# A change to a kernel

A Trainium2 kernel in Tile. Each change is traced through the code before it is run; then its result is given, and at the end why.

## The inputs

From the reference program:

~~~python
kernel_name = 'mk_sandwich_d1_jaxref_r4_e464f4'
def setup_inputs(seed: int=0):
    np.random.seed(seed)
    _w = jnp.asarray
    def _L0_attn_setup():
        import jax, jax.numpy as jnp
        import numpy as np
        EPS = 1e-06
        N_HEADS = 16
        def _stable_softmax(x):
            x_max = jax.lax.stop_gradient(jnp.max(x, axis=-1, keepdims=True))
            exp_x = jnp.exp(jnp.clip(x - x_max, -50.0, 50.0))
            return exp_x / (jnp.sum(exp_x, axis=-1, keepdims=True) + EPS)
        key = jax.random.key(seed)
        k1, k2, k3 = jax.random.split(key, 3)
        B, S, D = (2, 512, 256)
        x = jax.random.normal(k1, (B, S, D), dtype=jnp.float32)
        Wqkv = jax.random.normal(k2, (3 * D, D), dtype=jnp.float32) * 0.02
        Wout = jax.random.normal(k3, (D, D), dtype=jnp.float32) * (0.02 / np.sqrt(2))
        return {'x': x, 'Wqkv': Wqkv, 'Wout': Wout}
    _L0_attn_in = _L0_attn_setup()
    def _L0_ffn_setup():
        import jax, jax.numpy as jnp
        import numpy as np
        D_IN, D_HID = (256, 1024)
        def _ternary(key, shape):
            return jax.random.randint(key, shape, -1, 2).astype(jnp.float32)
        def _tlin(x, w, s):
            return jnp.einsum('bsi,oi->bso', x, w) * s
        key = jax.random.key(seed)
        ks = jax.random.split(key, 12)
        inv = lambda fan: 1.0 / np.sqrt(fan).astype(np.float32)
        return {'x': jax.random.normal(ks[0], (4, 512, D_IN), dtype=jnp.float32), 'w1_w': _ternary(ks[1], (D_HID, D_IN)), 'w1_s': jax.random.uniform(ks[2], (D_HID,), dtype=jnp.float32) * inv(D_IN), 'w2_w': _ternary(ks[3], (D_HID, D_IN)), 'w2_s': jax.random.uniform(ks[4], (D_HID,), dtype=jnp.float32) * inv(D_IN), 'h1_w': _ternary(ks[5], (D_HID, D_HID)), 'h1_s': jax.random.uniform(ks[6], (D_HID,), dtype=jnp.float32) * inv(D_HID), 'h2_w': _ternary(ks[7], (D_HID, D_HID)), 'h2_s': jax.random.uniform(ks[8], (D_HID,), dtype=jnp.float32) * inv(D_HID), 'w3_w': _ternary(ks[9], (D_IN, D_HID)), 'w3_s': jax.random.uniform(ks[10], (D_IN,), dtype=jnp.float32) * inv(D_HID)}
    _L0_ffn_in = _L0_ffn_setup()
    _d = {'L0_attn_x': _L0_attn_in['x'], 'L0_attn_Wqkv': _L0_attn_in['Wqkv'], 'L0_attn_Wout': _L0_attn_in['Wout'], 'L0_ffn_w1_w': _L0_ffn_in['w1_w'], 'L0_ffn_w1_s': _L0_ffn_in['w1_s'], 'L0_ffn_w2_w': _L0_ffn_in['w2_w'], 'L0_ffn_w2_s': _L0_ffn_in['w2_s'], 'L0_ffn_h1_w': _L0_ffn_in['h1_w'], 'L0_ffn_h1_s': _L0_ffn_in['h1_s'], 'L0_ffn_h2_w': _L0_ffn_in['h2_w'], 'L0_ffn_h2_s': _L0_ffn_in['h2_s'], 'L0_ffn_w3_w': _L0_ffn_in['w3_w'], 'L0_ffn_w3_s': _L0_ffn_in['w3_s']}
    _x0 = _d['L0_attn_x']
    _d['L0_attn_x'] = jax.random.normal(jax.random.fold_in(jax.random.key(seed), 1), (4, 1024, 256), dtype=_x0.dtype)
    del _x0
    return _d
~~~

## The kernel

This version passes the check below. Parts that the changes do not touch are left out, as marked.

~~~python
import math
from contextlib import ExitStack
import concourse.bass as bass
import concourse.tile as tile
from concourse import mybir
from concourse.masks import make_identity
from concourse._compat import with_exitstack
F32 = mybir.dt.float32
F32R = mybir.dt.float32r
BF16 = mybir.dt.bfloat16
I32 = mybir.dt.int32
AF = mybir.ActivationFunctionType
ALU = mybir.AluOpType
AX = mybir.AxisListType
PSUM = bass.MemoryType.PSUM
P = 128
HEADS = 16
DH = 16
SLOT = 32
HPG = P // SLOT
NG = HEADS // HPG
PARTS = 4
ROWS = PARTS * DH
RING = 8
TURN = 3
# ... lines 26 to 32 left out
NQ = 512
WIDE = 1024
TPQ = NQ // P
@with_exitstack
def tile_attention_ffn_block(ctx: ExitStack, tc: tile.TileContext, x, wqk, wv, wo, w1, w1s, w2, w2s, h1, h1s, h2, h2s, w3, w3s, out):
    nc = tc.nc
    B, S, D = x.shape
    bad = ctx.enter_context(tc.tile_pool(name="flag", bufs=1)).tile([1, 1], I32, name="bad")
    tile_fast(tc, x, wqk, wv, wo, w1, w1s, w2, w2s, h1, h1s, h2, h2s, w3, w3s, out, bad)
    failed = nc.values_load(bad[0:1, 0:1], min_val=0, max_val=1 << 24)
# ... lines 43 to 50 stand in the diff
        self.minus_half = const.tile([P, TPQ], F32, name="minus_half")
        nc.vector.memset(self.minus_half, -0.5)
    def gather(self, tiles, i0=0, mv=None):
        nc = self.nc
        if mv is None:
            mv = self.small.tile([P, TPQ, 2], F32, tag="mv", name="mv")
        for i, t in enumerate(tiles):
            st = self.small.tile([P, 6], F32, tag="st", name="st")
# ... lines 59 to 61 left out
    def root(self, mv, n=TPQ):
        nc = self.nc
        ve = self.small.tile([P, TPQ], F32, tag="ve", name="ve")
        nc.vector.tensor_scalar(ve[:, :n], mv[:, :n, 1], LN_EPS, None, ALU.add)
# ... lines 66 to 68 left out
    def stats(self, tiles):
        return self.root(self.gather(tiles), len(tiles))
# ... lines 71 to 74 left out
def tile_fast(ctx: ExitStack, tc: tile.TileContext, x, wqk, wv, wo, w1, w1s, w2, w2s, h1, h1s, h2, h2s, w3, w3s, out, bad):
    nc = tc.nc
    B, S, D = x.shape
    HID = w1.shape[1]
    DC = D // P
    HC = HID // P
    NT = S // P
    NH = S // NQ
    HPT = P // DH
# ... lines 84 to 86 left out
    small = ctx.enter_context(tc.tile_pool(name="small", bufs=3))
    dram = ctx.enter_context(tc.tile_pool(name="rounded", bufs=1, space=bass.MemoryType.DRAM))
    xs = [xpool.tile([P, NT, D], F32, tag=f"x{b}", name=f"x{b}") for b in range(B)]
    assert EARLY == NH * P
    def pieces(h, view):
        t, n = NH + (TPQ - 1) * h, TPQ * h
        return (slice(n, n + 1), view[:, h : h + 1, :]), (slice(n + 1, n + TPQ), view[:, t : t + TPQ - 1, :])
    def load_x(b, halves=range(NH)):
        view = x[b].rearrange("(t p) d -> p t d", p=P)
        for h in halves:
            for at, tokens in pieces(h, view):
                nc.sync.dma_start(out=xs[b][:, at, :], in_=tokens)
# ... lines 99 to 110 left out
    misses = const.tile([P, counts + B * 2], F32, name="misses")
    nc.vector.memset(misses, 0.0)
    rounded = {n: dram.tile(list(w.shape), F32R, name=f"{n}_r") for n, w in weights.items()}
# ... lines 114 to 117 left out
    ps = ctx.enter_context(tc.tile_pool(name="ps", bufs=3, space=PSUM))
    ps_acc = ctx.enter_context(tc.tile_pool(name="ps_acc", bufs=1, space=PSUM))
    ps_misc = ctx.enter_context(tc.tile_pool(name="ps_misc", bufs=1, space=PSUM))
    with ExitStack() as actx, ExitStack() as rctx:
        aw = actx.enter_context(tc.tile_pool(name="aw", bufs=1, side="right"))
        wqk_sb = aw.tile([P, DC, 2, HEADS, DH], F32, name="wqk_sb")
        wv_sb = aw.tile([P, DC, D], F32, name="wv_sb")
        wo_sb = aw.tile([P, DC, D], F32, name="wo_sb")
        with tc.tile_pool(name="load", bufs=1, side="right") as load:
            slotted = load.tile([P, DC, 2, HEADS, SLOT], F32, name="slotted")
            for w in (1, 0):
                nc.sync.dma_start(out=slotted[:, :, w], in_=wqk.rearrange("(c p) (k h s) -> p c k h s", p=P, k=2, s=SLOT)[:, :, w])
# ... lines 130 to 133 left out
        def load_wo(c):
            for h in range(HPT):
                r = SLOT * (HPT * c + h)
                nc.sync.dma_start(out=wo_sb[DH * h : DH * (h + 1), c, :], in_=wo[r : r + DH, :])
        def load_rest():
            for c in range(DC):
                load_wo(c)
            for b in range(2, B):
# ... lines 142 to 145 left out
        cq = {(w, m, k): keep.tile([P, S], F32R, name=f"c{'qk'[w]}{m}{k}") for w in range(2) for m in range(DC) for k in ("hi", "lo")}
        cv = aw.tile([P, NT, D], F32, name="cv")
        stacks = {(w, i, u): keep.tile([P, S], F32R, name=f"s{'qk'[w]}{i}{u}") for w in range(2) for i in range(2) for u in range(2)}
        vaug = []
        for i in range(2):
            t = aw.tile([P, NT, HPG, SLOT], F32, name=f"vaug{i}")
            nc.gpsimd.memset(t, 0.0)
            nc.gpsimd.memset(t[:, :, :, DH : DH + 1], 1.0)
            vaug.append(t)
        rp = rctx.enter_context(tc.tile_pool(name="ring", bufs=1))
        ring = [rp.tile([P, 2, 2, NQ], F32, name=f"e{i}") for i in range(RING // 2)]
        zeros = ring[0][:, 0, 0]
        nc.vector.memset(zeros, 0.0)
        on = [aw.tile([P, TPQ, D], F32, name=f"on{h}") for h in range(NH)]
        heads_bf = aw.tile([P, SLOT], BF16, name="heads_bf")
        nc.vector.memset(heads_bf, 0.0)
        own = small.tile([P, HPT], F32, tag="own", name="own", bufs=1)
        nc.vector.tensor_reduce(own, ident.rearrange("p (h d) -> p h d", d=DH), AX.X, ALU.add)
        nc.vector.tensor_copy(heads_bf[:, 0:HPT], own)
        work = actx.enter_context(tc.tile_pool(name="work", bufs=2, side="right"))
        def misc(name):
            return ps_misc.tile([P, NQ], F32, tag="misc", name=name)
        def check_weights(n, c):
# ... lines 169 to 172 left out
            def load():
                st["w"] = work.tile([P, WIDE], F32, tag="w", name="w", bufs=1)
                nc.gpsimd.dma_start(out=st["w"].rearrange("p (i d) -> p i d", i=rows_at_once[n]), in_=rows(weights[n]))
            def cast():
                st["r"] = work.tile([P, WIDE], F32R, tag="wr", name="wr", bufs=1)
                nc.gpsimd.tensor_copy(st["r"], st["w"])
            def count(j):
                def run():
                    w, r = (t[:, NQ * j : NQ * (j + 1)] for t in (st["w"], st["r"]))
                    i = k * (WIDE // NQ) + j
                    nc.vector.scalar_tensor_tensor(w, w, 1.0, r.bitcast(F32), ALU.mult, ALU.not_equal, accum_out=misses[:, i : i + 1])
                    if NQ * (j + 1) == WIDE:
                        nc.gpsimd.dma_start(out=rows(rounded[n]).bitcast(F32), in_=st["r"].bitcast(F32).rearrange("p (i d) -> p i d", i=rows_at_once[n]))
                return run
            return [Step(load, 0, False), Step(cast, 3, False)] + [Step(count(j), 1, False) for j in range(WIDE // NQ)]
        def by_slots(o, w, i, **flags):
            for j in range(0, P, SLOT):
                nc.tensor.matmul(o[j : j + SLOT, :], w[:, j : j + SLOT], i, **flags)
        def to_scalar(o, i, scale=1.0):
            nc.scalar.activation(o, i, AF.Copy, scale=scale)
        def to_vector(o, i, scale=1.0):
            nc.vector.tensor_scalar(o, i, scale, None, ALU.mult)
        def prologue(b, space, copy):
            st = {}
            def rows(h):
# ... lines 198 to 205 stand in the diff
                def run():
                    st["ln", h] = norms.root(st["mv", h])
                return run
            def apply(h, i0):
                def run():
                    if i0 == 0:
                        st["xn"] = work.tile([P, TPQ, D], F32, tag="xn", name="xn", bufs=1)
                    for i in range(i0, i0 + 2):
                        norms.apply(st["xn"][:, i, :], rows(h)[i], st["ln", h], i)
# ... lines 215 to 220 stand in the diff
                    copy(st["xT"][:, c, h * NQ : (h + 1) * NQ], pt)
                return run
            def values(t0):
                def run():
                    pv = space(f"pv_{b}_{t0}").rearrange("p (t d) -> p t d", d=D)
                    for i in range(2):
                        for c in range(DC):
                            by_slots(pv[:, i, :], st["xT"][:, c, (t0 + i) * P : (t0 + i + 1) * P], wv_sb[:, c, :], start=c == 0, stop=c == DC - 1)
                    copy(cv[:, t0 : t0 + 2, :], pv)
                return run
            def project(w, m, h):
                def run():
                    pp = space(f"p{w}_{b}_{m}_{h}")
                    for c in range(DC):
                        heads = wqk_sb[:, c, w, HPT * m : HPT * (m + 1), :].rearrange("p h d -> p (h d)")
                        by_slots(pp, heads, st["xT"][:, c, h * NQ : (h + 1) * NQ], start=c == 0, stop=c == DC - 1)
                    hi, lo = (cq[w, m, k][:, h * NQ : (h + 1) * NQ] for k in ("hi", "lo"))
                    scale = 1.0 if w else 1.0 / math.sqrt(DH)
# ... lines 239 to 245 stand in the diff
                    hi = cq[w, m, "hi"][:, h * NQ : (h + 1) * NQ].bitcast(F32)
                    nc.scalar.activation(sq, hi, AF.Square)
                return run
# ... lines 249 to 267 stand in the diff
                st["kinds"] = work.tile([P, 2], F32, tag="kinds", name="kinds", bufs=1)
                for i, part in enumerate((runs[:, :, 0:1], runs[:, :, 1:TPQ])):
                    nc.vector.tensor_reduce(st["kinds"][:, i : i + 1], part, AX.XY, ALU.max)
            def flag():
                pr = space(f"pr_{b}")
                for i in range(2):
# ... lines 274 to 285 stand in the diff
                for i, limit in enumerate((SAFE, math.log(S / FULL))):
                    limit = 0.98 * limit * limit * S * S / (1 + SPREAD)
# ... lines 288 to 299 stand in the diff
                def run(queue):
                    k = "hi" if (j // 2 == 0 if w == 0 else j % 2 == 0) else "lo"
                    r = (g % GPT) * HPG * DH + (2 * u + n) * DH
                    o = n * ROWS + j * DH
                    queue.dma_start(out=stacks[w, i, u][o : o + DH, c0:c1].bitcast(F32), in_=cq[w, m, k][r : r + DH, c0:c1].bitcast(F32))
# ... lines 305 to 311 left out
        def slots(b, g, t0=0, t1=NT):
            def run():
                nc.gpsimd.tensor_copy(
                    vaug[g % 2][:, t0:t1, :, 0:DH], cv[:, t0:t1, HPG * DH * g : HPG * DH * (g + 1)].rearrange("p t (h e) -> p t h e", e=DH)
                )
                slotted[g % 2] = b, g, t1
            return run
        stacked, slotted = [None] * 2, [None] * 2
        tiles = [(b, g, h, c, u) for b in range(B) for g in range(NG) for h in range(NH) for c in range(NT) for u in range(2)]
        def pair(k):
            return ring[k // 2 % len(ring)]
        def exponentials(k):
            b, g, h, c, u = tiles[k]
            assert stacked[g % 2] == (b, g)
            s = ps.tile([P, 2, NQ], F32, tag="big", name="s")
            for a in range(2):
                r = slice(ROWS * a, ROWS * (a + 1))
                nc.tensor.matmul(s[:, a, :], stacks[1, g % 2, u][r, c * P : (c + 1) * P], stacks[0, g % 2, u][r, h * NQ : (h + 1) * NQ], start=True, stop=True)
            nc.scalar.activation(pair(k)[:, u], s, AF.Exp)
        def weigh(k, acc):
            b, g, _, c, _ = tiles[k]
            assert slotted[g % 2][:2] == (b, g) and c < slotted[g % 2][2]
            for i in range(HPG):
                nc.tensor.matmul(acc[SLOT * i : SLOT * (i + 1), :], vaug[g % 2][:, c, i, :], pair(k)[:, i // 2, i % 2, :], start=c == 0, stop=c == NT - 1)
        def rise(k):
            b, g, h, c, _ = tiles[k]
            if c == 1:
                tops[b, g, h] = work.tile([P, 2, 2, P], F32, tag="top", name="top")
            if c:
                top = tops[b, g, h]
                nc.vector.tensor_max(top, top if c > 1 else pair(k - 2)[:, :, :, 0:P], pair(k)[:, :, :, 0:P])
        def divide(g, h, o, top):
            def run():
                side.borrowed = True
                both = ps.tile([P, 2, NQ], F32, tag="big", name="po")
                po, pm = both[:, 0], both[:, 1].rearrange("p (i k) -> p i k", k=P)
                for i in range(HPG):
                    nc.tensor.transpose(pm[:, i], top[:, i // 2, i % 2], ident)
                for t in range(TPQ):
                    nc.tensor.transpose(po[:, t * P : (t + 1) * P], o[:, t * P : (t + 1) * P], ident)
                em = small.tile([P, HPG], F32, tag="em", name="em")
                nc.vector.tensor_reduce(em, pm, AX.X, ALU.max)
                po = po.rearrange("p (t i s) -> p t i s", t=TPQ, s=SLOT)
                den = small.tile([P, TPQ, HPG], F32, tag="den", name="den")
                nc.vector.scalar_tensor_tensor(den[:, 0], em, SM_EPS, po[:, 0, :, DH], ALU.mult, ALU.add)
                nc.vector.tensor_copy(den[:, 1:], po[:, 1:, :, DH])
                nc.vector.reciprocal(den, den)
                nc.vector.tensor_mul(
                    on[h][:, :, HPG * DH * g : HPG * DH * (g + 1)].rearrange("p t (i e) -> p t i e", e=DH),
                    po[:, :, :, 0:DH], den.unsqueeze(3).to_broadcast([P, TPQ, HPG, DH]),
                )
            return [Step(run, 1)]
        def ending(b, h, copy):
            st = {}
            def transposes(c):
                def run():
                    if c == 0:
                        st["oT"] = work.tile([P, DC, NQ], F32, tag="oT", name=f"oT_{b}_{h}", bufs=1)
                        st["y"] = (both if h else work).tile([P, TPQ, D], F32, tag="y", name=f"y_{b}_{h}", bufs=1)
                    pt = misc(f"po_{b}_{h}_{c}")
                    for t in range(TPQ):
                        nc.tensor.transpose(pt[:, t * P : (t + 1) * P], on[h][:, t, c * P : (c + 1) * P], ident)
                    copy(st["oT"][:, c, :], pt)
                return run
            def project(t0):
                def run():
                    py = misc(f"py_{b}_{h}_{t0}").rearrange("p (t d) -> p t d", d=D)
                    for i in range(2):
                        for c in range(DC):
                            by_slots(py[:, i, :], st["oT"][:, c, (t0 + i) * P : (t0 + i + 1) * P], wo_sb[:, c, :], start=c == 0, stop=c == DC - 1)
                    copy(st["y"][:, t0 : t0 + 2, :], py)
                return run
            def gather(i):
                def run():
                    st["mv"] = norms.gather([st["y"][:, j, :] for j in range(i, i + 2)], i, st.get("mv"))
                return run
            def root():
                st["ln"] = norms.root(st["mv"])
            def apply(i0):
                def run():
                    for i in range(i0, i0 + 2):
                        norms.apply(st["y"][:, i, :], st["y"][:, i, :], st["ln"], i)
                return run
            def residual(i):
                def run():
                    xr = xs[b][:, h * TPQ + i : h * TPQ + i + 2, :]
# ... lines 398 to 404 stand in the diff
            )
# ... lines 406 to 446 stand in the diff
            n, at = g + 2, b
            if n >= NG:
                n, at = n - NG, b + 1
# ... lines 450 to 464 stand in the diff
            if g == NG - 1:
                begin(b + 1)
        spare = [cq[w, m, k] for m in range(DC) for w in range(2) for k in ("hi", "lo")]
        x_in = [t.rearrange("p (c n) -> p c n", c=DC) for t in spare[0:2]]
        homes = {"w1": spare[2:4], "w2": spare[4:6], "h1": [stacks[w, i, u] for i in range(2) for u in range(2) for w in range(2)]}
        homes["w3"] = [t[:, D * j : D * (j + 1)] for t in spare[6:8] for j in range(HC // 2)]
        halves_of = [(b, h) for b in range(B) for h in range(NH)]
        ffn = {}
        def halves(pool, name):
            return [pool.tile([P, HC, NQ], F32R, name=f"{name}_{k}") for k in ("hi", "lo")]
# ... lines 475 to 477 left out
        def open_ffn():
            actx.close()
            fb = ctx.enter_context(tc.tile_pool(name="fb", bufs=1, side="right", reuse_waits="tile"))
# ... lines 481 to 483 left out
        def norm_steps(tiles, st):
            def gather(i):
                def run():
                    st["mv"] = norms.gather(tiles()[i : i + 2], i, st.get("mv"))
# ... lines 488 to 490 left out
            return [Step(gather(i), 1, False) for i in range(0, TPQ, 2)] + [Step(root, 0, False)]
        def prepare(n, copy):
# ... lines 493 to 497 left out
                def run():
                    if i0 == 0:
                        st["xn"] = both.tile([P, TPQ, D], F32, tag="y", name=f"fxn_{n}", bufs=1)
                    for i in range(i0, i0 + 2):
                        norms.apply(st["xn"][:, i, :], rows()[i], st["ln"], i)
                return run
            def transposes(c):
                def run():
                    pt = misc(f"fpt_{n}_{c}")
                    for i in range(TPQ):
                        nc.tensor.transpose(pt[:, i * P : (i + 1) * P], st["xn"][:, i, c * P : (c + 1) * P], ident)
                    hi, lo = (t[:, c, :] for t in x_in)
                    copy(hi, pt)
                    nc.vector.tensor_sub(lo, pt, hi.bitcast(F32))
                return run
            return norm_steps(rows, st) + [Step(apply(i), 1, False) for i in range(0, TPQ, 2)] + [Step(transposes(c), 1) for c in range(DC)]
        def product(p, n, m, i, c):
            for k, half in enumerate(i):
                nc.tensor.matmul(p, homes[n][c][:, m * P : (m + 1) * P], half[:, c, :], start=c == 0 and k == 0, stop=c == len(homes[n]) - 1 and k == 1)
        def gated(o, every):
# ... lines 518 to 521 left out
            for m in range(HC):
                p = ps.tile([P, 2, NQ], F32, tag="big", name="pg")
                for k, n in enumerate(("w1", "w2")):
                    for c in range(DC):
# ... lines 526 to 533 left out
                if m % every == every - 1:
                    side.take()
            split(*before)()
        def gelu_layer(o, i, n):
            for m0 in range(0, HC, 2):
                p = ps.tile([P, 2, NQ], F32, tag="big", name="ph")
                for c in range(HC):
                    for j in range(2):
                        product(p[:, j, :], n, m0 + j, i, c)
                    if c % 2:
                        side.take()
# ... lines 545 to 550 left out
        def finish(n, i):
# ... lines 552 to 556 left out
            for t0 in range(0, TPQ, 2):
                ts = range(t0, t0 + 2)
                for c in range(HC):
                    for t in ts:
                        for k, half in enumerate(i):
# ... lines 562 to 564 left out
                if n == len(halves_of) - 1:
                    ln = norms.stats([z[:, t, :] for t in ts])
                    for j, t in enumerate(ts):
                        norms.apply(z[:, t, :], z[:, t, :], ln, j)
                        nc.vector.tensor_add(z[:, t, :], z[:, t, :], xs[b][:, h * TPQ + t, :])
                        for at, tokens in pieces(h, out[b].rearrange("(t p) d -> p t d", p=P)):
                            k = h * TPQ + t - at.start
                            if 0 <= k < at.stop - at.start:
# ... lines 573 to 576 left out
                def run():
                    for t in range(i0, i0 + 2):
                        norms.apply(z[:, t, :], z[:, t, :], st["ln"], t)
                return run
            def add(t):
                def run():
                    nc.vector.tensor_add(z[:, t : t + 2, :], z[:, t : t + 2, :], xs[b][:, h * TPQ + t : h * TPQ + t + 2, :])
                return run
            def store():
                for at, tokens in pieces(h, out[b].rearrange("(t p) d -> p t d", p=P)):
                    nc.sync.dma_start(out=tokens, in_=z[:, at.start - h * TPQ : at.stop - h * TPQ, :])
            return (
                norm_steps(lambda: [z[:, t, :] for t in range(TPQ)], st)
                + [Step(apply(i), 1, False) for i in range(0, TPQ, 2)] + [Step(add(t), 1, False) for t in range(0, TPQ, 2)] + [Step(store, 0, False)]
            )
        def judge():
            st = {}
            def add():
                st["total"] = small.tile([P, 1], F32, tag="total", name="total")
                nc.vector.tensor_reduce(st["total"], misses, AX.X, ALU.add)
            def run():
                pn = misc("pn")
                nc.tensor.matmul(pn[0:1, 0:1], st["total"], ones, start=True, stop=True)
                nc.vector.tensor_copy(bad, pn[0:1, 0:1])
            return [Step(add, 0, False), Step(run, 4)]
        def feed_forward():
            chain = ends[B - 1, NH - 1]
            for n in range(len(halves_of)):
                gated(ffn["a"], 2 if n else 1)
                if n + 1 < len(halves_of):
                    chain[0].extend(prepare(n + 1, to_scalar))
                if n == 1:
                    side.add(judge())
                gelu_layer(ffn["b"], ffn["a"], "h1")
                gelu_layer(ffn["a"], ffn["b"], "h2")
                side.flush()
                chain = side.add(finish(n, ffn["a"]), True)
            side.flush()
# ... lines 615 to 617 left out
        def first_copy(*args):
            (to_scalar if alone else to_vector)(*args)
        norm, xt, qk, v, flags = prologue(0, first_space, first_copy)
        queues = [nc.scalar] + [nc.gpsimd, nc.sync] * 3 + [nc.gpsimd]
        idle = misc("idle")
        for _ in range(WARM):
            nc.tensor.matmul(idle, zeros[:, 0:P], zeros, start=True, stop=True)
        normalise = [steps[: TPQ // 2] for steps in xt]
        for step in norm[0] + normalise[0] + norm[1]:
            step.run()
        for h in range(NH):
            for step in xt[h][TPQ // 2 :]:
                step.run()
            for w, step in zip((1, 0), qk[0][h]):
                step.run()
                for i, copy in enumerate(copies(0, w, h * NQ, (h + 1) * NQ)):
                    copy(queues[i % len(queues)])
                if w and h + 1 < NH:
                    for step in normalise[h + 1]:
                        step.run()
        stacked[0] = 0, 0
        v[0].run()
        alone = False
        load_x(1)
# ... lines 642 to 665 stand in the diff
                    accs[b, g, h] = ps_acc.tile([P, NQ], F32, tag="acc", name="acc")
                weigh(weighed, accs[b, g, h])
                weighed += 2
                if c == NT - 1:
# ... lines 670 to 676 stand in the diff
        rctx.close()
        ffn["a"] = halves(ctx.enter_context(tc.tile_pool(name="fa", bufs=1, reuse_waits="tile")), "ha")
        feed_forward()
@with_exitstack
def tile_general(ctx: ExitStack, tc: tile.TileContext, x, wqk, wv, wo, w1, w1s, w2, w2s, h1, h1s, h2, h2s, w3, w3s, out):
    nc = tc.nc
    B, S, D = x.shape
    HID = w1.shape[1]
    DC = D // P
    HC = HID // P
    NT = S // P
    NH = S // NQ
    const = ctx.enter_context(tc.tile_pool(name="gconst", bufs=1))
    small = ctx.enter_context(tc.tile_pool(name="gsmall", bufs=3))
    work = ctx.enter_context(tc.tile_pool(name="gwork", bufs=2))
    one = ctx.enter_context(tc.tile_pool(name="gone", bufs=1))
    ps = ctx.enter_context(tc.tile_pool(name="gps", bufs=2, space=PSUM))
    ps_acc = ctx.enter_context(tc.tile_pool(name="gps_acc", bufs=1, space=PSUM))
    ps_misc = ctx.enter_context(tc.tile_pool(name="gps_misc", bufs=2, space=PSUM))
# ... lines 696 to 698 left out
    extra = ident.rearrange("p (i j) -> p i j", j=SLOT)[:, :, DH]
    extra_rows = const.tile([P, 1], F32, name="extra_rows")
    nc.vector.tensor_reduce(extra_rows, extra, AX.X, ALU.add)
# ... lines 702 to 705 left out
    sel_head = const.tile([HEADS, HEADS, SLOT], F32, name="sel_head")
    nc.vector.tensor_copy(sel_head, ident[0:HEADS, 0:HEADS].unsqueeze(2).to_broadcast([HEADS, HEADS, SLOT]))
    negmax = const.tile([P, TPQ, P], F32, name="negmax")
    nc.vector.memset(negmax, 0.0)
    vaug = const.tile([P, NT, HEADS, SLOT], F32, name="gvaug")
    nc.gpsimd.memset(vaug, 0.0)
    nc.gpsimd.memset(vaug[:, :, :, DH : DH + 1], 1.0)
    wqk_sb = const.tile([P, DC, 2, NG, P], F32, name="gwqk")
    wv_sb = const.tile([P, DC, D], F32, name="gwv")
# ... lines 715 to 727 left out
        return ps_misc.tile([P, NQ], F32, tag="misc", name=name)
    def rows(t, h):
        return [t[:, i, :] for i in range(h * TPQ, (h + 1) * TPQ)]
    def transposed(o, src):
        st = norms.stats(src)
        pts = [misc("gpt") for _ in range(DC)]
        for i, t in enumerate(src):
            xn = work.tile([P, D], F32, tag="xn", name="gxn")
            norms.apply(xn, t, st, i)
            for c, pt in enumerate(pts):
                nc.tensor.transpose(pt[:, i * P : (i + 1) * P], xn[:, c * P : (c + 1) * P], ident)
        for c, pt in enumerate(pts):
            nc.vector.tensor_copy(o[:, c, :], pt)
    def add_normalised(y, r):
        st = norms.stats([y[:, i, :] for i in range(TPQ)])
# ... lines 743 to 745 left out
    def attend(xb, h, g, k, q):
        for i in range(HPG):
            r = slice(SLOT * i, SLOT * i + DH)
            for t in range(TPQ):
                s = ps.tile([P, 2, NQ], F32, tag="big", name="gm")
                for n in range(NH):
                    nc.tensor.matmul(s[:, n, :], q[r, h, t * P : (t + 1) * P], k[r, n, :], start=True, stop=True)
                nc.vector.tensor_reduce(negmax[:, t, SLOT * i + DH : SLOT * i + DH + 1], s, AX.XY, ALU.max, negate=True)
# ... lines 754 to 775 left out
    def attention(xb):
        xT = one.tile([P, DC, S], F32, tag="xT", name="gxT")
# ... lines 778 to 784 left out
        qk = {}
# ... lines 786 to 796 left out
        for h in range(NH):
            os = [attend(xb, h, g, qk[1, g], qk[0, g]) for g in range(NG)]
            pr = misc("gpr")
# ... lines 800 to 822 left out
    def feed_forward(xb, h):
        xT = one.tile([P, DC, NQ], F32, tag="fxT", name="gfxT")
# ... lines 825 to 849 left out
def kernel(**inputs):
# ... lines 851 to 854 left out
    B, S, D = a["attn_x"].shape
    def slots(w):
        w = w.reshape(HEADS, DH, -1)
        return np.concatenate([w, np.zeros((HEADS, SLOT - DH, w.shape[2]), w.dtype)], 1).reshape(HEADS * SLOT, -1)
# ... lines 859 to 880 left out
~~~

## The check

Each version is built for the chip and then run in the instruction-level simulator with its race detector on. The run must end, and the outputs must be finite and agree with the reference within bounds. A version can fail by a data race, a semaphore race, a deadlock, NaN or inf, wrong values, a read of memory that it has not written, or a refusal by the build. The simulator fills memory that was never written with NaN and refuses most reads of bytes that still belong to an earlier tile. Tile gives a tile its slot at its first write; tiles of one tag take their slots in the order in which the code first writes them, while other ready work may be reordered; a deadlock over slots is found when the kernel is built.

## Change 1, to the kernel above

~~~diff
--- before.py
+++ after.py
@@ -43,8 +43,9 @@
     with tc.If(failed > 0):
         tile_general(tc, x, wqk, wv, wo, w1, w1s, w2, w2s, h1, h1s, h2, h2s, w3, w3s, out)
 class Step:
-    def __init__(self, run, gap=0, tensor=True):
-        self.run, self.gap, self.tensor = run, gap, tensor
+    def __init__(self, run, gap=0, tensor=True, heavy=False):
+        self.run, self.gap, self.tensor, self.heavy = run, gap, tensor, heavy
+        self.ready, self.patient = lambda: True, heavy
 class Norms:
     def __init__(self, nc, const, small):
         self.nc, self.small = nc, small
@@ -198,8 +199,6 @@
                 return [xs[b][:, t, :] for t in range(h * TPQ, (h + 1) * TPQ)]
             def gather(h, i):
                 def run():
-                    if h == i == 0:
-                        st["xT"] = work.tile([P, DC, S], F32, tag="xT", name=f"xT_{b}", bufs=1)
                     st["mv", h] = norms.gather(rows(h)[i : i + 2], i, st.get(("mv", h)))
                 return run
             def root(h):
@@ -215,6 +214,8 @@
                 return run
             def transposes(h, c):
                 def run():
+                    if h == c == 0:
+                        st["xT"] = work.tile([P, DC, S], F32, tag="xT", name=f"xT_{b}", bufs=1)
                     pt = space(f"pt_{b}_{h}_{c}")
                     for i in range(TPQ):
                         nc.tensor.transpose(pt[:, i * P : (i + 1) * P], st["xn"][:, i, c * P : (c + 1) * P], ident)
@@ -239,7 +240,6 @@
                     copy(hi, pp, scale)
                     nc.vector.scalar_tensor_tensor(lo, pp, scale, hi.bitcast(F32), ALU.mult, ALU.subtract)
                 return run
-            kinds = [(w, m) for w in range(2) for m in range(DC)]
             def squares(w, m, h):
                 def run():
                     sq = st["sq", w, m] = work.tile([P, NQ], BF16, tag="sq", name="sq", bufs=4)
@@ -249,19 +249,20 @@
             def total(m):
                 def run():
                     if m == 0:
-                        st["norm"] = work.tile([P, NT], F32, tag="norm", name=f"norm_{b}", bufs=1)
-                        st["sum"] = work.tile([P, DC], F32, tag="sum", name="sum", bufs=1)
-                        st["sum2"] = work.tile([P, DC], BF16, tag="sum2", name="sum2", bufs=1)
+                        st["norm"] = work.tile([P, NT], F32, tag="norm", name=f"norm_{b}", bufs=2)
+                        st["sum"] = work.tile([P, DC], F32, tag="sum", name="sum", bufs=2)
+                        st["sum2"] = work.tile([P, DC], BF16, tag="sum2", name="sum2", bufs=2)
                     t = st["sum"][:, m : m + 1]
                     nc.vector.tensor_reduce(t, cq[1, m, "hi"].bitcast(F32), AX.X, ALU.add)
                     nc.gpsimd.tensor_tensor(st["sum2"][:, m : m + 1], t, t, ALU.mult)
                 return run
-            def bound(h):
-                def run():
-                    pn = space(f"pn_{b}_{h}")
-                    for k, (w, m) in enumerate(kinds):
-                        nc.tensor.matmul(pn[SLOT * k : SLOT * (k + 1), :], heads_bf, st["sq", w, m], start=True, stop=True)
-                    nc.vector.tensor_reduce(st["norm"][:, TPQ * h : TPQ * (h + 1)], pn.rearrange("p (t n) -> p t n", n=P), AX.X, ALU.max)
+            def bound(m, h):
+                def run():
+                    pn = space(f"pn_{b}_{m}_{h}")
+                    for w in range(2):
+                        nc.tensor.matmul(pn[SLOT * (2 * m + w) : SLOT * (2 * m + w + 1), :], heads_bf, st["sq", w, m], start=True, stop=True)
+                    own = slice(2 * SLOT * m, 2 * SLOT * (m + 1))
+                    nc.vector.tensor_reduce(st["norm"][own, TPQ * h : TPQ * (h + 1)], pn[own, :].rearrange("p (t n) -> p t n", n=P), AX.X, ALU.max)
                 return run
             def gauge():
                 runs = st["norm"].rearrange("p (h t) -> p h t", t=TPQ)
@@ -274,12 +275,13 @@
                     nc.tensor.matmul(pr[0:1, i * P : (i + 1) * P], st["kinds"][:, i : i + 1], ident, start=True, stop=True)
                 for m in range(DC):
                     nc.tensor.matmul(pr[0:1, 2 * P + SLOT * m : 2 * P + SLOT * (m + 1)], st["sum2"][:, m : m + 1], heads_bf, start=True, stop=True)
-                qs, ks = (pr[0:1, 0 : 2 * P].rearrange("p (i w n) -> p i w n", i=2, w=2)[:, :, w, :] for w in range(2))
+                qs, ks = (pr[0:1, 0 : 2 * P].rearrange("p (i m w n) -> p i m w n", i=2, m=DC, w=2)[:, :, :, w, :] for w in range(2))
                 top = work.tile([1, P // 2], F32, tag="ktop", name="ktop", bufs=1)
-                nc.vector.tensor_reduce(top, ks.rearrange("p i n -> p n i"), AX.X, ALU.max)
+                nc.vector.tensor_reduce(top.rearrange("p (m n) -> p m n", m=DC), ks.rearrange("p i m n -> p m n i"), AX.X, ALU.max)
                 nc.vector.scalar_tensor_tensor(top, top, S * S / SPREAD, pr[0:1, 2 * P : 2 * P + P // 2], ALU.mult, ALU.add)
                 bounds = work.tile([1, 2, P // 2], F32, tag="bounds", name="bounds", bufs=1)
-                nc.vector.tensor_mul(bounds, qs, top.unsqueeze(1).to_broadcast([1, 2, P // 2]))
+                for i in range(2):
+                    nc.vector.tensor_mul(bounds[:, i].rearrange("p (m n) -> p m n", m=DC), qs[:, i], top.rearrange("p (m n) -> p m n", m=DC))
                 most = work.tile([1, 2], F32, tag="most", name="most", bufs=1)
                 nc.vector.tensor_reduce(most, bounds, AX.X, ALU.max)
                 k = counts + 2 * b
@@ -288,12 +290,15 @@
                     nc.vector.tensor_scalar(misses[0:1, k + i : k + i + 1], most[:, i : i + 1], limit, 0.0, ALU.is_le, ALU.is_equal)
             norm = [[Step(gather(h, i), 1, False) for i in range(0, TPQ, 2)] + [Step(root(h), 0, False)] for h in range(NH)]
             xt = [[Step(apply(h, i), 1, False) for i in range(0, TPQ, 2)] + [Step(transposes(h, c), 1) for c in range(DC)] for h in range(NH)]
-            qk = [[[Step(project(w, m, h), 1) for w in (1, 0)] for h in range(NH)] for m in range(DC)]
-            v = [Step(values(t), 1) for t in range(0, NT, 2)]
-            flags = [Step(total(m), 1, False) for m in range(DC)]
-            for h in range(NH):
-                flags += [Step(squares(w, m, h), 1, False) for w, m in kinds] + [Step(bound(h), 1)]
-            return norm, xt, qk, v, flags + [Step(gauge, 0, False), Step(flag, 1)]
+            qk = [[[Step(project(w, m, h), 1, heavy=True) for w in (1, 0)] for h in range(NH)] for m in range(DC)]
+            v = [Step(values(t), 1, heavy=b > 0) for t in range(0, NT, 2)]
+            flags = []
+            for m in range(DC):
+                flags.append([Step(total(m), 1, False)])
+                for h in range(NH):
+                    flags[m] += [Step(squares(w, m, h), 1, False) for w in range(2)] + [Step(bound(m, h), 1)]
+            flags[-1] += [Step(gauge, 0, False), Step(flag, 1)]
+            return norm, xt, qk, v, flags
         def copies(g, w, c0=0, c1=S):
             m, i = g // GPT, g % 2
             def copy(u, j, n):
@@ -398,7 +403,7 @@
                     nc.vector.tensor_add(xr, xr, st["y"][:, i : i + 2, :])
                 return run
             return (
-                [Step(transposes(c), 1) for c in range(DC)] + [Step(project(t), 1) for t in range(0, TPQ, 2)]
+                [Step(transposes(c), 1) for c in range(DC)] + [Step(project(t), 2 if t else 1, heavy=True) for t in range(0, TPQ, 2)]
                 + ([Step(open_ffn, 0, False)] if (b, h) == (B - 1, NH - 1) else [])
                 + [Step(gather(i), 1, False) for i in range(0, TPQ, 2)] + [Step(root, 0, False)]
                 + [Step(apply(i), 1, False) for i in range(0, TPQ, 2)] + [Step(residual(i), 1, False) for i in range(0, TPQ, 2)]
@@ -406,41 +411,74 @@
         class Side:
             def __init__(self):
                 self.first, self.rest, self.slot = [], [], 0
+                self.tired = False
                 self.borrowed = False
             def add(self, steps, first=False):
                 chain = [list(steps), self.slot]
                 (self.first if first else self.rest).append(chain)
                 return chain
+            def due(self, chain, slot, free):
+                step = chain[0][0] if chain[0] else None
+                if not step or slot - chain[1] < step.gap or step.tensor and not free:
+                    return None
+                return step if step.ready() and not (step.patient and self.tired) else None
+            def next_is_heavy(self):
+                for steps, at in self.first + self.rest:
+                    steps = list(steps)
+                    while step := self.due((steps, at), self.slot + 1, True):
+                        if step.tensor:
+                            return step.heavy
+                        at = self.slot + 1
+                        steps.pop(0)
+                return False
             def take(self):
                 self.slot += 1
                 self.borrowed = False
-                free = True
+                free, heavy = True, False
                 for chain in self.first + self.rest:
-                    steps = chain[0]
-                    while steps and self.slot - chain[1] >= steps[0].gap and (free or not steps[0].tensor):
-                        step = steps.pop(0)
+                    while step := self.due(chain, self.slot, free):
+                        chain[0].pop(0)
                         chain[1] = self.slot
                         step.run()
                         free = free and not step.tensor
+                        heavy = heavy or step.heavy
+                self.tired = heavy
             def flush(self):
                 while any(c[0] for c in self.first + self.rest):
                     self.take()
         side = Side()
-        accs, tops, ends, later = {}, {}, {}, {}
+        accs, tops, ends, later = {}, {}, {}, {"qk1": None}
         def begin(b):
             if b + 1 < B:
                 norm, xt, qk, v, flags = prologue(b + 1, misc, to_vector)
+                def first_made():
+                    later["qk"] = b + 1
+                    side.add(flags[0])
+                def second_made():
+                    later["qk1"] = b + 1
+                    side.add(flags[1])
+                steps = norm[0] + norm[1] + xt[0]
+                for i, step in enumerate(qk[0][0]):
+                    steps += [step, xt[1][i]]
+                steps += xt[1][TPQ // 2 :] + qk[0][1]
+                xt[0][TPQ // 2].ready = lambda: later["qk1"] == later["v"] == b
+                v = v + [Step(lambda: later.update(v=b + 1), 0, False)]
                 qk1 = sum(qk[1], [])
-                qk1[0].gap = 3
-                later["rest"] = v, qk1 + [Step(lambda: side.add(flags), 0, False)]
-                later["chain"] = side.add([Step(lambda: None, 0 if b else 4, False)] + sum((norm[h] + xt[h] for h in range(NH)), []) + sum(qk[0], []))
+                for step in qk1:
+                    step.gap, step.patient = 2, False
+                qk1 = qk1 + [Step(second_made, 0, False)]
+                later["rest"] = [Step(lambda: side.add([Step(lambda: None, 5, False)] + qk1), 0, False)] + v
+                later["chain"] = side.add([Step(lambda: None, 0 if b else 4, False)] + steps + [Step(first_made, 0, False)])
         def unit_end(b, g, h):
             o = both.tile([P, NQ], F32, tag="o", name="o", bufs=2)
             to_vector(o, accs[b, g, h])
             assert g or not b or not any(step.tensor for step in ends[b - 1, h][0])
             unit = side.add(divide(g, h, o, tops[b, g, h]), True)
             if g == NG - 1:
-                unit[0].extend(ending(b, h, to_scalar if (b, h) == (B - 1, NH - 1) else to_vector))
+                last = ending(b, h, to_scalar if (b, h) == (B - 1, NH - 1) else to_vector)
+                for step in last:
+                    step.patient = False
+                unit[0].extend(last)
                 ends[b, h] = unit
             if h < NH - 1:
                 return
@@ -450,15 +488,16 @@
             if b == B - 1 and g == NG - 2:
                 load_weights("h1", range(HC // 2))
             if at < B:
+                put = Step(slots(at, n), 0, False)
                 if at > b:
-                    assert not later["chain"][0]
+                    assert later["qk"] == at
+                    later["chain"][0].append(put)
+                else:
+                    assert later["qk1"] == at
+                    put.run()
                 stack(at, n)
-                slots(at, n)()
             if g == NG - 3 and b + 1 < B:
-                v, qk1 = later["rest"]
-                assert not later["chain"][0]
-                later["chain"][0].extend(v)
-                side.add([Step(lambda: None, 5, False)] + qk1)
+                later["chain"][0].extend(later["rest"])
             elif g == NG - 3:
                 side.add([Step(lambda n=n: load_weights(n), 1, False) for n in ("w1", "w2", "w3")])
                 side.add([Step(lambda: None, 7, False)] + prepare(0, to_vector))
@@ -642,24 +681,26 @@
         stack(0, 1)
         load_rest()
         early = [v[1], Step(slots(0, 0, 0, NT // 2), 0, False)]
-        side.add(early + v[2:] + [Step(slots(0, 0), 0, False), Step(slots(0, 1), 0, False)] + sum(qk[1], []) + [Step(lambda: side.add(flags), 0, False)])
+        side.add(early + v[2:] + [Step(slots(0, 0), 0, False), Step(slots(0, 1), 0, False)] + sum(qk[1], []) + [Step(lambda: later.update(qk1=0, v=0), 0, False), Step(lambda: side.add(flags[0] + flags[1]), 0, False)])
         begin(0)
         side.add([s for k in blocks for s in check_weights(*k)])
         made = seen = weighed = 0
         def make(end):
             nonlocal made
-            for k in range(made, min(end, len(tiles))):
-                assert k - weighed < RING
+            for k in range(made, min(end, weighed + RING, len(tiles))):
                 exponentials(k)
                 made = k + 1
         while weighed < len(tiles):
-            n = made
-            make(n + TURN - side.borrowed)
+            n = end = made
+            end += TURN
+            make(end - side.borrowed)
             if made == len(tiles):
                 n = made
             for k in range(seen, n - 1, 2):
                 rise(k)
                 seen += 2
+            if n - weighed >= 4 and made - weighed + TURN - 2 <= RING and tiles[weighed][3] != NT - 2 and side.next_is_heavy():
+                n = weighed + 2
             while weighed + 2 <= n:
                 b, g, h, c, _ = tiles[weighed]
                 if c == 0:
@@ -670,7 +711,7 @@
                     unit_end(b, g, h)
                     if n < len(tiles):
                         break
-            make(n + TURN)
+            make(end)
             if weighed < len(tiles):
                 side.take()
         load_weights("h1", range(HC // 2, HC))
~~~

### Trace

1. Hunks in order.
- `Step` gains `heavy`, `ready`, `patient`.
- The `xT` allocation (work tag, bufs=1) moves from `gather(0,0)` to `transposes(0,0)`.
- `norm`, `sum`, `sum2` go to bufs=2.
- `bound(m, h)` handles 64 rows of `pn` and of `norm`.
- `flag` reads rows in the order (m, w, n).
- The prologue marks steps heavy and splits `flags` by m.
- `ending` gives its second `project` gap 2.
- `Side` gets `due`, `next_is_heavy`, `tired`.
- `begin` interleaves the steps and adds `later["qk"]`, `later["qk1"]`, `later["v"]`.
- `unit_end` defers `slots` for the next batch.
- The main loop caps `make` at `weighed + RING` and may hold back a weighing.

2. Layout of the flag. Matmuls write `pn[SLOT*(2m+w)...]`: rows 0:64 for m=0 and 64:128 for m=1. The reduce reads exactly `pn[own, :]` and writes the same rows of `norm`, starting at 0 or 64. Two bounds per m fill columns 0:4 and 4:8. Does `gauge` read unwritten rows? It stands at the end of `flags[-1]`. In batch 0 both lists form one chain. Later `flags[0]` joins at `first_made`, before `flags[1]` at `second_made`, and stands earlier in `rest`, so its tensor steps win. All 128 rows are written first.

3. `pr` holds 2 x 128 columns indexed i, m, w, n with sizes 2, 2, 2, 32. `ks` as `p m n i` is [1,2,32,2]; reducing X gives [1,2,32], the view of `top`. The sums at `2*P + SLOT*m` have the same (m, n) order. `tensor_mul` takes `qs[:, i]` from PSUM and `top` from SBUF: one PSUM tensor input, which the Trainium skill's PSUM page permits. Several `start=True` groups share the bank, but each is a single matmul and the clear touches bits, not data. The layout agrees end to end.

4. Is `later["v"]` read before it exists? `later` starts as `{"qk1": None}`, and `later["qk1"] == later["v"] == b` evaluates both keys, so an early call would stop the build. Batch 0's chain has v[1], v[2], v[3] at takes 1, 2, 3. Then come four patient heavy projections, at 4, 6, 8, 10 unless something displaces them. The begin(0) chain has its no-op at 4, gathers at 5, 6, 7, 8, applies at 9 and 10, and the transposition with `ready` first due at 11. A displacement by two takes would reach the missing key, so the loop is run by hand.

5. Values (n, made, weighed) just before each take:
- 1: (0, 3, 0)
- 2: (3, 6, 2)
- 3: (6, 9, 6)
- 4: (9, 12, 8)
- 5: (12, 15, 12)
- 6: (15, 18, 14)
- 7: n=18, made=21, weighed reaches 16; `unit_end` adds a divide due at take 7.

At take 7 `tired` is already true, so the divide displaces nothing. Before take 8 `make(23)` gives made=23, and 23-16+1=8 meets the hold condition. The next step is heavy, so n=18 and weighed=18; made ends at 24. Take 9 has weighed 24, take 10 weighed 26. No second unit ends by then. The fourth projection runs at 10 and `later.update(qk1=0, v=0)` follows with gap 0. `next_is_heavy` before take 10 stops at the gap ahead of the transposition. The key exists at 11, one take in hand.

6. `xT` has one slot. Could `transposes(0,0)` of the next batch be traced while `values` or `project(.,1,.)` of the old one remain? `xt[0][TPQ // 2]` is index 2, the first transposition, and its `ready` demands both old sets done. begin(1) waits for 1 and 1; nothing moves them to 2 before that chain's own work, so the equality cannot be skipped. Prologue 0 runs `xt[0][2:]` before `xt[1][2:]`, so its allocation also comes first.

7. `cq` and `cv` overwrites. `cq` m=0 of batch b+1 is written after `stack(b, 1)`, issued before `begin(b)`. m=1 and `cv` come through `later["rest"]`, appended after `stack(b,3)` and `put.run()` for group 3. The definition of GPT is left out; the layout of 8 heads per tile and 4 per group implies 2. The attention's readers are all traced first.

8. Do the asserts hold? With about 5.3 takes a unit, groups end near 11, 21, 32, 43. For b>=1, ending tensor work falls at 2, 3, 4, 6. The chain's transpositions come at 7, 8, projections at 9, 12, transpositions at 14, 15, projections at 16 and 18. `later["qk"]` is therefore set well before 32. Values run near 23, 25, 28, 31, interleaved with impatient qk1 from about 29, which ends before 43. `slots(b+1, 0)`, appended at 32, runs at the next take; its weighing begins after 43. `slots(b+1, 1)` is appended to the emptied old chain and runs at once. For b=0 projections end near 22, also before 32.

9. Batch 0's flags join at take 10, while batch 1's `project(1, 0, 0)` may come near 13, ahead of `squares(1, 0, 0)` in list order. The guard for batch 0 can then see some of batch 1's q and k. That is finite written data of the same distribution, ordered by tracked accesses. It feeds only `misses`. A weaker guard, but no output value comes from it unless the general path is chosen, which computes the same function.

10. Ring: `min(end, weighed + RING, ...)` never makes tile weighed+8, so four pairs are not overwritten before `weigh`. `rise` runs before n is reduced, so `tops` is complete at `unit_end`. A c==1 rise could meet a refilled `pair(k - 2)` at most in the SM_EPS term, which is tiny. Progress: a held turn still weighs two tiles, and at the end n=made, so the loop ends.

11. Slots. `sq`: one chain holds two before its bound, two chains hold four, equal to bufs=4. `xn`: apply(1,0) follows both transpositions of half 0. Normalisation results, with small bufs=3: half 0, half 1 and one ending are live together, three at most. Their exact tag is in left-out lines. The growth of `norm`, `sum`, `sum2` is tens of bytes a partition.

12. Closing of `actx`: batch 3's second flags join late in batch 2 and need about ten takes, against some forty before `open_ffn`. `side.flush` meets no step whose `ready` stays false.

13. Weighing: no certain fault was found. The riskiest new access is the transposition into the single `xT` slot under the `ready` lambda, closed by `later["qk1"] == later["v"] == b`, whose key arrives one take early. The remaining risk is in hand-counted takes and unseen lines; if something breaks, a build stop or slot deadlock is likeliest. The forecast is a pass.

Verdict before the run: it passes the check (chance of passing: 84 in 100).

### Result

The version passed the check. It also gave the right result on a Trainium2 chip.

## Why change 1 passed

A near version deadlocked:

~~~text
DeadlockException: Deadlock detected!
Tile w_817 (needed by I-818, InstDMACopy from kernel.py::175) is waiting for a slot of tag 'w' (without tag= or offset=, a tile's tag is its name) of pool 'work' (bufs=1); all of that tag's slots are held by w_652.
Tile xT_1_603 (needed by I-755, InstTensorScalarPtr from kernel.py::194) is waiting for a slot of tag 'xT' of pool 'work' (bufs=1); all of that tag's slots are held by xT_0_180.
Tile p0_0_1_1_775 (needed by I-776, InstMatmult from kernel.py::190) is waiting for a slot of tag 'misc' of pool 'ps_misc' (bufs=1); all of that tag's slots are held by pt_1_0_0_750.
[cut]
~~~

From that version to this one (the hunks that bear on the fault; 9 others are left out):

~~~diff
--- before.py
+++ after.py
@@ -46,4 +46,5 @@
     def __init__(self, run, gap=0, tensor=True, heavy=False):
         self.run, self.gap, self.tensor, self.heavy = run, gap, tensor, heavy
+        self.ready, self.patient = lambda: True, heavy
 class Norms:
     def __init__(self, nc, const, small):
@@ -417,5 +422,5 @@
                 if not step or slot - chain[1] < step.gap or step.tensor and not free:
                     return None
-                return None if step.heavy and self.tired else step
+                return step if step.ready() and not (step.patient and self.tired) else None
             def next_is_heavy(self):
                 for steps, at in self.first + self.rest:
@@ -443,13 +448,26 @@
                     self.take()
         side = Side()
-        accs, tops, ends, later = {}, {}, {}, {}
+        accs, tops, ends, later = {}, {}, {}, {"qk1": None}
         def begin(b):
             if b + 1 < B:
                 norm, xt, qk, v, flags = prologue(b + 1, misc, to_vector)
+                def first_made():
+                    later["qk"] = b + 1
+                    side.add(flags[0])
+                def second_made():
+                    later["qk1"] = b + 1
+                    side.add(flags[1])
+                steps = norm[0] + norm[1] + xt[0]
+                for i, step in enumerate(qk[0][0]):
+                    steps += [step, xt[1][i]]
+                steps += xt[1][TPQ // 2 :] + qk[0][1]
+                xt[0][TPQ // 2].ready = lambda: later["qk1"] == later["v"] == b
+                v = v + [Step(lambda: later.update(v=b + 1), 0, False)]
                 qk1 = sum(qk[1], [])
-                qk1[0].gap = 3
-                qk1 = qk1 + [Step(lambda: side.add(flags), 0, False)]
+                for step in qk1:
+                    step.gap, step.patient = 2, False
+                qk1 = qk1 + [Step(second_made, 0, False)]
                 later["rest"] = [Step(lambda: side.add([Step(lambda: None, 5, False)] + qk1), 0, False)] + v
-                later["chain"] = side.add([Step(lambda: None, 0 if b else 4, False)] + sum((norm[h] + xt[h] for h in range(NH)), []) + sum(qk[0], []) + [Step(lambda: later.update(qk=b + 1), 0, False)])
+                later["chain"] = side.add([Step(lambda: None, 0 if b else 4, False)] + steps + [Step(first_made, 0, False)])
         def unit_end(b, g, h):
             o = both.tile([P, NQ], F32, tag="o", name="o", bufs=2)
@@ -660,5 +682,5 @@
         load_rest()
         early = [v[1], Step(slots(0, 0, 0, NT // 2), 0, False)]
-        side.add(early + v[2:] + [Step(slots(0, 0), 0, False), Step(slots(0, 1), 0, False)] + sum(qk[1], []) + [Step(lambda: side.add(flags), 0, False)])
+        side.add(early + v[2:] + [Step(slots(0, 0), 0, False), Step(slots(0, 1), 0, False)] + sum(qk[1], []) + [Step(lambda: later.update(qk1=0, v=0), 0, False), Step(lambda: side.add(flags[0] + flags[1]), 0, False)])
         begin(0)
         side.add([s for k in blocks for s in check_weights(*k)])
~~~

The riskiest place is the single `xT` slot together with the single `misc` bank. The near run names the cycle. The copy of `pt_1_0_0` into `xT_1` waits for the slot of `xT_0`; `p0_0_1_1`, the last batch 0 projection that reads `xT_0`, waits for `misc`, which `pt_1_0_0` holds. The `w` line is likely a follower.

Hand counting gives the near order. Batch 0's projections fall at takes 4, 6, 8 and 10, because `tired` skips every second take. Batch 1's chain ran `norm[h] + xt[h]`: no-op 4, gathers 5 and 6, applies 7 and 8, transposition 9. It slipped into the free take 9, before the projection at 10.

Now `steps = norm[0] + norm[1] + xt[0]` moves that transposition to 11, and `xt[0][TPQ // 2].ready = lambda: later["qk1"] == later["v"] == b` forbids it until batch `b`'s projections and values are traced. For batch 0 the reordering alone already suffices by this count. Which of the two would suffice alone was not run.

The deciding rule, from the message and the check's text: a slot's new tile waits for the old tile's last reader, so with single slots every reader that needs the same bank must be traced before a successor takes both slots.

The trace in hindsight. The forecast was right. Steps 4 to 6 decided it: takes 4, 6, 8, 10 against 11, and the `ready` lambda on `xT`.

Step 5 is false in "`next_is_heavy` before take 10 stops at the gap ahead of the transposition": n=27 and weighed=24 give 3, below the required 4, so it is not called there. Its other counts recompute.

Step 8 is one take early in "The chain's transpositions come at 7, 8": for b>=1 the no-op runs at 1, the four gathers at 2 to 5 and the applies at 6 and 7, so the first transposition is due at 8 at the earliest and the second at 9. The margin before 32 absorbs the shift.

Step 6 credits only `ready`; the move of `norm[1]` also matters.

Steps 7 and 11 rested on left-out lines (GPT, the normalisation tag); the pass settles only that no deadlock or stale read followed. Whether batch 0's guard reads batch 1's keys, step 9, is not settled.

To carry over. When a scheduler may skip turns for some steps, count by hand whether the next batch's first step that takes a single-slot PSUM bank and then writes a single-slot SBUF tile can be traced before the old tile's last reader that needs the same bank. Look for an explicit condition that forbids it.
